# A change to a kernel

A Trainium2 kernel in raw Bass. Each change is traced through the code before it is run; then its result is given, and at the end why.

## The inputs

From the reference program:

~~~python
kernel_name = 'mk_conv_attn_hybrid_d2_conv_nchw128_c48a10'
~~~

The reference program's inputs, by name, type and shape:

~~~text
x: float32 [4, 128, 64, 64]
L0_conv_norm_w: float32 [128]
L0_conv_norm_b: float32 [128]
L0_conv_Wq: float32 [128, 128]
L0_conv_bq: float32 [128]
L0_conv_Wk: float32 [128, 128]
L0_conv_bk: float32 [128]
L0_conv_Wv: float32 [128, 128]
L0_conv_bv: float32 [128]
L0_conv_Wo: float32 [128, 128]
L0_conv_bo: float32 [128]
L1_attn_W_kv: float32 [2048, 128]
L1_attn_q_proj: float32 [8, 128]
L1_ffn_router_w: float32 [128, 8]
L1_ffn_router_b: float32 [8]
L1_ffn_expert_w: float32 [8, 128, 128]
L1_ffn_expert_b: float32 [8, 128]
~~~

## The kernel

This version passes the check below. Parts that the changes do not touch are left out, as marked.

~~~python
from collections import namedtuple
from contextlib import ExitStack
import concourse.bass as bass
from concourse import mybir
F32 = mybir.dt.float32
F32R = mybir.dt.float32r
ALU = mybir.AluOpType
ACT = mybir.ActivationFunctionType
AX = mybir.AxisListType
ds = bass.ds
C = 128
BANK = 512
# ... lines 13 to 20 stand in the diff
    QT = QB // C
    NB = N // QB
    KT = N // C
    CK = N // BANK
    GT = BANK // C
    BLOCKS = B * NB
    TILES = BLOCKS * KT
    HALF = 2 * C
    QUAD = 32
    E = router_w.shape[1]
    HEADS = W_kv.shape[0] // (2 * C)
# ... lines 32 to 37 left out
    QRING = 3
    x_v = x.rearrange("b c h w -> b c (h w)")
# ... lines 40 to 47 stand in the diff
        kd_hi, kd_lo = sb("kd_hi", [C, N], F32R), sb("kd_lo", [C, N], F32R)
        v_hi, v_lo = sb("v_hi", [C, KT, C], F32R), sb("v_lo", [C, KT, C], F32R)
# ... lines 50 to 54 left out
        ident, gavg, center = both.ident, sb("gavg", [C, C]), sb("center", [C, C])
        kp, w_hi, w_lo = both.w, both.w[:, 0:4 * BANK], both.w[:, 4 * BANK:8 * BANK]
        ew, rwz, mc = both.ew[:].rearrange("p e c -> p (e c)"), both.rwz, both.mc
        rw, wsum = sb("rw", [C, router_w.shape[1]]), sb("wsum", [C, 2 * HEADS])
        wkv = kd[:, 0:4 * BANK].rearrange("p (x c) -> p x c", c=C)
        ewf, lsq = kd[:, 4 * BANK:6 * BANK], xb[:, 0, 0:4 * BANK].rearrange("p (b n) -> p b n", n=BANK)
        v_r, rs_r = kd[:, 6 * BANK:7 * BANK], kd[:, 7 * BANK:8 * BANK]
# ... lines 62 to 76 left out
        rinv = sb("rinv", [C, 2, QT])
        rb_sb = sb("rb_sb", [C, 2, QB])
        inv_d = nc.dram_tensor("inverse_rows", (BLOCKS, C * QT), F32, kind="Internal").ap()
        def psum(name, shape):
# ... lines 81 to 87 stand in the diff
        ec_pe, ec_act, sqa_act, mean_pe, m2_act, sqmean_pe, diff_dve, var_dve, ln_act, rs_act = (
            sem(n + "_0") for n in ("ec_pe", "ec_act", "sqa_act", "mean_pe", "m2_act", "sqmean_pe", "diff_dve", "var_dve",
                                    "ln_act", "rs_act"))
        const_a, const_b = sem("const_a"), sem("const_b")
        wt_pe, wt_cp, wp_pe, wp_cp = sem("wt_pe"), sem("wt_cp"), sem("wp_pe"), sem("wp_cp")
        bn_done, gn_step, gn_tmp = sem("bn_done"), sem("gn_step"), sem("gn_tmp")
        gn_pe, gn_ln, gn_rs, h_done = sem("gn_pe"), sem("gn_ln"), sem("gn_rs"), sem("h_done")
        kp_pe, k_cp, k_cp32, k_diff, k_h, k_l = (sem(n) for n in ("kp_pe", "k_cp", "k_cp32", "k_diff", "k_h", "k_l"))
        vp_pe, v_h, v_l = sem("vp_pe"), sem("v_h"), sem("v_l")
        q_pe, q_h, q_l = sem("q_pe"), sem("q_h"), sem("q_l")
        m_pe, m_max, nm_done, sh_done = sem("m_pe"), sem("m_max"), sem("nm_done"), sem("sh_done")
        s_pe, exp_done, hi_done, lo_done, sum_done, pv_pe = (
            sem(n) for n in ("s_pe", "exp_done", "hi_done", "lo_done", "sum_done", "pv_pe"))
        den_h, den_l, den_pe, den_held, diag_sum, inv_done, inv_out, on_done, t_done = (
# ... lines 102 to 108 stand in the diff
        def at(g):
            n, t = divmod(g, KT)
# ... lines 111 to 119 left out
        def wrapped(g, place):
            n, t, b, i = at(g)
            if i == NB - 1 and b + 1 < B and t >= place and (t - place) % GT == 0:
                return b + 1, (t - place) // GT
# ... lines 124 to 131 stand in the diff
                sp.dma_start(t[:], d).then_inc(w_in, 16)
            for i, d in enumerate((norm_w, norm_b, bq, bk, bv, bo)):
                sp.dma_start(cols[:, i:i + 1], d.rearrange("(c o) -> c o", o=1)).then_inc(w_in, 16)
            for b in range(B):
                if b + 1 < B:
                    sp.wait_ge(x_in, 32 * (b + 1))
                    after(sp, t_out, 16 * b * NB)
                    for c in range(2):
                        sp.dma_start(xb[:, (b + 1) % 2, c * N // 2:(c + 1) * N // 2],
                                     x_v[b + 1, :, c * N // 2:(c + 1) * N // 2]).then_inc(x_in, 16)
                for i in range(NB):
                    n = b * NB + i
                    if n == W_AT - 1:
                        sp.wait_ge(k_l, B * CK)
                        sp.dma_start(wkv, W_kv.rearrange("(h d two) c -> d h two c", h=HEADS, two=2)).then_inc(wkv_in, 16)
                        sp.dma_start(ewf.rearrange("p (e c) -> p e c", c=C), expert_w.rearrange("e c d -> c e d")).then_inc(wkv_in, 16)
                        sp.dma_start(rw[:], router_w).then_inc(wkv_in, 16)
                    if n == L_AT - 1:
                        sp.wait_ge(q_pe, BLOCKS)
                        sp.wait_ge(t_out, 16 * n)
                        for m in range(2 * B):
                            u, a = divmod(m, B)
# ... lines 154 to 159 stand in the diff
                        for a in range(2):
                            sp.dma_start(both.rb[:, a, :], rs_d[0, a:a + 1, :].to_broadcast([C, QB])).then_inc(rb2_in, 16)
                    sp.wait_ge(inv_done, n + 1)
                    sp.dma_start(inv_d[n].rearrange("(p i) -> p i", i=QT), rinv[:, n % 2, :]).then_inc(inv_out, 16)
                    sp.wait_ge(inv_out, 16 * (n + 1))
                    after(sp, on_done, n - 1)
# ... lines 166 to 176 stand in the diff
            nc.gpsimd.memset(ones[:], 1.0).then_inc(const_b, 1)
            nc.gpsimd.memset(ones_r[:].bitcast(F32), 1.0).then_inc(const_b, 1)
# ... lines 179 to 188 left out
            def key_low(b, c):
                pool.wait_ge(k_h, b * CK + c + 1)
                sl = slice(c * BANK, (c + 1) * BANK)
                nc.gpsimd.tensor_tensor(kd_lo[:, sl], kd[:, sl], kd_hi[:, sl].bitcast(F32), ALU.subtract).then_inc(k_l, 1)
            def low(g):
# ... lines 194 to 196 left out
                nc.gpsimd.tensor_tensor(p_lo[:, r, :], pf[:, r, :], p_hi[:, r, :].bitcast(F32), ALU.subtract).then_inc(lo_done, 1)
            def low_den(n):
                pool.wait_ge(den_h, n + 1)
                nc.gpsimd.tensor_tensor(den_lo[:], den[:], den_hi[:].bitcast(F32), ALU.subtract).then_inc(den_l, 1)
            def difference(c):
                pool.wait_ge(k_cp32, c + 1)
                first, second = slice(c * BANK, c * BANK + HALF), slice(c * BANK + HALF, (c + 1) * BANK)
                if c == 0:
                    nc.gpsimd.tensor_copy(kd[:, first], k32[:, 0, 0:HALF])
                else:
                    nc.gpsimd.tensor_tensor(kd[:, first], k32[:, c % 2, 0:HALF], k32[:, 1 - c % 2, HALF:BANK], ALU.subtract)
                nc.gpsimd.tensor_tensor(kd[:, second], k32[:, c % 2, HALF:BANK], k32[:, c % 2, 0:HALF],
                                        ALU.subtract).then_inc(k_diff, 1)
# ... lines 210 to 214 left out
            nc.gpsimd.memset(mc[:], 1.0 / C).then_inc(cst, 1)
            nc.gpsimd.memset(rwz[:], 0.0).then_inc(cst, 1)
            for g in range(TILES + 1):
                if g >= 1:
                    low(g - 1)
                if KT <= g < TILES and g % KT == 3:
# ... lines 221 to 228 stand in the diff
                    pe.wait_ge(q_l, (b - 1) * NB + NB - 1)
                    pe.wait_ge(den_held, (b - 1) * NB + NB - 3)
                pe.matmul(pj_ps[:, 0:2], gavg[:], mom[:], start=True, stop=True).then_inc(gn_pe, 1)
            def project_q(n):
# ... lines 233 to 247 left out
                if n == E_AT + 2:
                    pe.wait_ge(ec_act, 3)
                s = n % NB
                pe.matmul(pj_ps[:], wq[:], hn[:, s * QB:(s + 1) * QB], start=True, stop=True).then_inc(q_pe, 1)
            def project_k(b, c):
# ... lines 253 to 265 left out
                pe.matmul(dst, wk[:], hn[:, c * BANK:(c + 1) * BANK], start=True, stop=True).then_inc(kp_pe, 1)
            def project_v(b, c):
# ... lines 268 to 277 left out
                for i in range(GT):
                    kt = c * GT + i
                    mm = pe.matmul(pj_ps[:, i * C:(i + 1) * C], hn[:, kt * C:(kt + 1) * C], wvo[:], start=True, stop=True)
                mm.then_inc(vp_pe, 1)
            def turn_weights(g):
# ... lines 283 to 287 left out
                for i in range(GT):
                    mm = pe.transpose(pj_ps[:, i * C:(i + 1) * C], wkv[:, g * GT + i, :], ident[:])
                mm.then_inc(wt_pe2, 1)
            def center_experts(g):
# ... lines 292 to 295 left out
                else:
                    pe.wait_ge(ec_act, g)
                if g < 2:
                    pe.matmul(pj_ps[:], center[:], ewf[:, g * BANK:(g + 1) * BANK], start=True, stop=True).then_inc(ec_pe, 1)
                else:
                    pe.matmul(pj_ps[:, 0:E], center[:], rw[:], start=True, stop=True).then_inc(ec_pe, 1)
            def token_means():
# ... lines 303 to 305 left out
                for a in range(B):
                    mm = pe.matmul(pj_ps[QUAD * a:QUAD * (a + 1), :], mc[:], both.tp[:, a, :], start=True, stop=True)
                mm.then_inc(mean_pe, 1)
            def token_square_means():
                pe.wait_ge(m2_act, 1)
                pe.wait_ge(sqa_act, B)
                for a in range(B):
                    mm = pe.matmul(pj_ps[QUAD * a:QUAD * (a + 1), :], mc[:], lsq[:, a, :], start=True, stop=True)
# ... lines 314 to 352 left out
            def denominators(n):
# ... lines 354 to 369 left out
                else:
                    pe.wait_ge(sum_done, (n + 1) * KT)
                    for i in range(QT):
                        mm = pe.matmul(pj_ps[:, i:i + 1], den[:, i * C:(i + 1) * C], ones[:, 0:1], start=True, stop=True)
                    mm.then_inc(den_pe, 1)
            pe.wait_ge(w_in, 160)
# ... lines 376 to 393 left out
            for g in range(TILES + LAG):
# ... lines 395 to 401 left out
                if g < TILES:
# ... lines 403 to 418 left out
                    if n == L_AT and t == 13:
                        token_square_means()
# ... lines 421 to 428 stand in the diff
                nc.scalar.activation(q_hi[:, n % QRING, :], pj_ps[:], ACT.Identity, bias=bqc).then_inc(q_h, 1)
            def hold_k(b, c):
# ... lines 431 to 434 left out
                nc.scalar.activation(kp[:, c * BANK:(c + 1) * BANK], src, ACT.Identity, bias=bkc).then_inc(k_cp, 1)
                after(act, k_diff, b * CK + c)
                nc.scalar.activation(k32[:, c % 2, :], src, ACT.Identity, bias=bkc).then_inc(k_cp32, 1)
            def high_k(b, c):
# ... lines 439 to 441 left out
                sl = slice(c * BANK, (c + 1) * BANK)
# ... lines 443 to 472 left out
            def normalise(b, c):
# ... lines 474 to 476 left out
                nc.scalar.activation(hn[:, c * BANK:(c + 1) * BANK], xb[:, b % 2, c * BANK:(c + 1) * BANK], ACT.Identity,
                                     bias=gb[:], scale=ga[:]).then_inc(h_done, 1)
            def high_weights(g):
                act.wait_ge(wt_pe2, g + 1)
                act.wait_ge(m_pe, TILES)
                nc.scalar.copy(w_hi[:, g * BANK:(g + 1) * BANK], pj_ps[:]).then_inc(wt_hi, 1)
            def hold_experts(g):
                act.wait_ge(ec_pe, g + 1)
                if g < 2:
                    nc.scalar.copy(ew[:, g * BANK:(g + 1) * BANK], pj_ps[:]).then_inc(ec_act, 1)
                else:
                    act.wait_ge(cst, 2)
                    nc.scalar.copy(rwz[:, 0:E], pj_ps[:, 0:E]).then_inc(ec_act, 1)
            def square_tokens(a):
                act.wait_ge(tp_in, 16 * 2 * B)
                act.wait_ge(t_out, 16 * (B - 1) * NB)
                nc.scalar.activation(lsq[:, a, :], both.tp[:, a, :], ACT.Square).then_inc(sqa_act, 1)
# ... lines 494 to 496 left out
            def token_scale(part):
# ... lines 498 to 500 left out
                else:
                    act.wait_ge(ln_act, 1)
                    nc.scalar.activation(rs_r, rs_r, ACT.Exp, scale=-0.5).then_inc(rs_act, 1)
# ... lines 504 to 522 left out
            for g in range(TILES + 1):
# ... lines 524 to 528 left out
                if g < TILES:
# ... lines 530 to 553 left out
                    if i == NB - 3 and b + 1 < B:
                        if t == 14:
# ... lines 556 to 563 stand in the diff
                                               in1=q_hi[:, n % QRING, :].bitcast(F32), op0=ALU.add,
                                               op1=ALU.subtract).then_inc(q_l, 1)
            def difference(b, c):
# ... lines 567 to 569 left out
                first, second = slice(c * BANK, c * BANK + HALF), slice(c * BANK + HALF, (c + 1) * BANK)
                if c == 0:
                    nc.vector.tensor_scalar(kd[:, first], src[:, 0:HALF], bkc, None, ALU.add)
                else:
                    nc.vector.scalar_tensor_tensor(out=kd[:, first], in0=src[:, 0:HALF], scalar=bkc,
                                                   in1=k32[:, 1 - c % 2, HALF:BANK], op0=ALU.add, op1=ALU.subtract)
                nc.vector.scalar_tensor_tensor(out=kd[:, second], in0=src[:, HALF:BANK], scalar=bkc,
                                               in1=k32[:, c % 2, 0:HALF], op0=ALU.add, op1=ALU.subtract).then_inc(k_diff, 1)
            def low_v(b, c):
                dve.wait_ge(v_h, b * CK + c + 1)
                dst = slice(c * GT, (c + 1) * GT)
                nc.vector.tensor_tensor(v_lo[:, dst, :].rearrange("p a c -> p (a c)"), pj_ps[:],
                                        v_hi[:, dst, :].rearrange("p a c -> p (a c)").bitcast(F32),
                                        ALU.subtract).then_inc(v_l, 1)
# ... lines 584 to 607 left out
            def inverse(n):
# ... lines 609 to 614 left out
                nc.vector.tensor_tensor(blocks, pj_ps[:].rearrange("p (i c) -> p i c", i=QT),
                                        ident[:].unsqueeze(1).to_broadcast([C, QT, C]), ALU.mult).then_inc(den_held, 1)
# ... lines 617 to 620 left out
            def finish(n):
                b, i = divmod(n, NB)
                dve.wait_ge(pv_pe, (n + 1) * KT)
                dve.wait_ge(rb_in[n % 2], 16 * (n // 2 + 1))
# ... lines 625 to 632 left out
            def moments(b, c):
                if c == 0 and b:
                    dve.wait_ge(x_in, 32 * (b + 1))
# ... lines 636 to 652 left out
            def scale_shift(b):
# ... lines 654 to 658 left out
                nc.vector.tensor_tensor(gb[:], gnb, gtmp[:], ALU.subtract).then_inc(gn_step, 1)
# ... lines 660 to 668 left out
            def low_weights(g):
                dve.wait_ge(wt_hi, g + 1)
                cols = slice(g * BANK, (g + 1) * BANK)
                nc.vector.tensor_tensor(w_lo[:, cols], pj_ps[:], w_hi[:, cols].bitcast(F32), ALU.subtract).then_inc(wt_lo, 1)
            def token_variance():
                dve.wait_ge(sqmean_pe, 1)
                dve.wait_ge(m2_act, 1)
                nc.vector.tensor_tensor(v_r, pj_ps[:], v_r, ALU.subtract).then_inc(diff_dve, 1)
                dve.wait_ge(diff_dve, 1)
                nc.vector.tensor_scalar(v_r, v_r, 0.0, None, ALU.max).then_inc(var_dve, 1)
            dve.wait_ge(x_in, 32)
# ... lines 680 to 694 left out
            for g in range(TILES + 1):
# ... lines 696 to 700 left out
                if g < TILES:
# ... lines 702 to 725 left out
                    if i == NB - 3 and b + 1 < B:
                        if t == 10:
                            channel_moments(b + 1)
                        if t == 13:
                            group_variance(b + 1)
# ... lines 731 to 738 stand in the diff
    E = router_w.shape[1]
    TOK = BANK
    SUPERS = N // TOK
    NBLK = B * SUPERS
    TT = TOK // C
    QUAD = 32
    GRP = TT * B
    V_LAG, F_LAG, G_LAG, X_LAG = 5, 11, 4, 6
    FREE = NBLK - (F_LAG - V_LAG) - 1
    STEPS = NBLK + F_LAG
    NP, NV, NX = 8, 9, 7
    HALF = HEADS // 2
    YP, YC = 6, (2, 5)
    PAIRS = E // 2
# ... lines 753 to 756 left out
    gates_d = nc.dram_tensor("gate_rows", (SUPERS, B, E, TOK), F32, kind="Internal").ap()
    rows_d = nc.dram_tensor("weight_rows", (SUPERS, B * 2, HALF, TOK), F32, kind="Internal").ap()
    with ExitStack() as ctx:
        def sb(name, shape, dt=F32):
            return ctx.enter_context(nc.sbuf_tensor(name, shape, dt))
# ... lines 762 to 768 stand in the diff
        ebf = sb("ebf", [C, C])
        eb_hi, eb_lo = sb("eb_hi", [C, B, C], F32R), sb("eb_lo", [C, B, C], F32R)
        qcol = sb("qcol", [C, HEADS])
        qz = sb("qz", [C, HEADS, QUAD + 7])
        ez = sb("ez", [C, QUAD])
        rbias = sb("rbias", [C, E])
# ... lines 775 to 785 stand in the diff
        carry = sb("carry", [C, B, HEADS])
        xg = sb("xg", [C, 2, 2, TOK])
        gb = sb("gate_b", [C, 2, HALF, TOK])
        m_r, e_r, u_r, b_r = (sb(n, [C, TOK]) for n in ("m_r", "e_r", "u_r", "b_r"))
        v_r = sb("v_r", [C, TOK])
        l_sb = sb("l_sb", [C, TOK])
        var2, rst2 = sb("var2", [C, GRP]), sb("rst2", [C, GRP])
        msq2 = sb("msq2", [C, GRP])
        top1, top2, place1, place2, share, gap = (sb(n, [C, GRP]) for n in ("top1", "top2", "place1", "place2", "share", "gap"))
# ... lines 795 to 805 stand in the diff
        b_in = [sem(f"b_in{i}") for i in range(3)]
        rb_in = [sem(f"rb_in{i}") for i in range(2)]
        w_in, rows_out, rs_out = (sem(n) for n in ("w_in", "rows_out", "rs_out"))
        cst0, cst1, cst2, cst3 = (sem(n) for n in ("cst0", "cst1", "cst2", "cst3"))
        sqa_act, mean_pe, m2_act, sqmean_pe, diff_dve, var_dve, ln_act, rs_act = (
            sem(n) for n in ("sqa_act", "mean_pe", "m2_act", "sqmean_pe", "diff_dve", "var_dve", "ln_act", "rs_act"))
        xf_pool, xh_act, xl_pool = sem("xf_pool"), sem("xh_act"), sem("xl_pool")
        k_pe, k_act, s_pe = sem("k_pe"), sem("k_act"), sem("s_pe")
        m_dve, d_dve, e_act, u_dve, ri_dve, b_dve = (
            sem(n) for n in ("m_dve", "d_dve", "e_act", "u_dve", "ri_dve", "b_dve"))
        v_pe, v_act, a_act, z_dve, y_dve, y_pool, t2_dve = (
            sem(n) for n in ("v_pe", "v_act", "a_act", "z_dve", "y_dve", "y_pool", "t2_dve"))
        sqb_act, lg_pe, lg_act, lt_pe = sem("sqb_act"), sem("lg_pe"), sem("lg_act"), sem("lt_pe")
        var2_dve, msq2_act, ln2_act, rst2_act, gate, th_act = (
            sem(n) for n in ("var2_dve", "msq2_act", "ln2_act", "rst2_act", "gate", "th_act"))
        gt_pe, gt_act, gr_act, gr_out, xg_pool, xg_dve, x_pe, out_dve = (
# ... lines 822 to 828 stand in the diff
        def place(i):
            s, b = divmod(i, B)
            return s, b, slice(s * TOK, (s + 1) * TOK)
        def stage(i):
            return 0 <= i < NBLK
        def value_bank(v, h):
            return v_ps[:, (v * HEADS + h) % 3, :]
# ... lines 836 to 839 left out
        def sum_bank(f):
            return v_ps[:, 0, :] if spare_bank(f) else mo_ps[:]
        def expert_slot(e):
            return X_LAG + min(e, E - 2)
        def turned():
            return st_ps[:].rearrange("p (g r) -> p g r", r=QUAD)
# ... lines 846 to 856 left out
        def twice(t):
            return t.unsqueeze(1).to_broadcast([C, 2, TOK])
        def rows_at(j):
            return j // B - 1 if j % B == 0 and 0 <= j // B - 1 < SUPERS else None
        def norm1_at(j, r):
            return j // B + 1 if j % B == r and j // B + 1 < SUPERS else None
# ... lines 863 to 870 stand in the diff
                sp.dma_start(tp[:, i % NP, :], t_dram[:, b * N + s * TOK:b * N + (s + 1) * TOK]).then_inc(tp_in[i % NP], 16)
            def load_v(i):
                s, b, cols = place(i)
                if i >= NV:
                    sp.wait_ge(t_out[i % NV], 16 * (i // NV))
                sp.dma_start(tv[:, i % NV, :], t_dram[:, b * N + s * TOK:b * N + (s + 1) * TOK]).then_inc(tv_in[i % NV], 16)
            def store(i):
                s, b, cols = place(i)
                sp.wait_ge(out_dve, i + 1)
                sp.dma_start(out_v[b, :, cols], tv[:, i % NV, :]).then_inc(t_out[i % NV], 16)
            def norm_rows(s):
                sp.wait_ge(rs_act, s)
                for b in range(B):
                    sp.dma_start(rs_d[s, b:b + 1, :], v_r[QUAD * b:QUAD * b + 1, :]).then_inc(rs_out, 16)
            def norm_spread(i):
# ... lines 886 to 888 left out
                sp.dma_start(rb[:, i % 2, :], rs_d[s, b:b + 1, :].to_broadcast([C, TOK])).then_inc(rb_in[i % 2], 16)
            def weight_rows(s):
                sp.wait_ge(b_dve, s + 1)
                for g in range(4):
                    sp.dma_start(rows_d[s, :, g, :], b_r[QUAD * g:QUAD * g + 2 * B, :]).then_inc(rows_out, 16)
            def weight_spread(i, j):
# ... lines 895 to 901 left out
                sp.dma_start(bq[:, q % 3, :, :].rearrange("p g n -> p (g n)"),
                             src.to_broadcast([C, HALF * TOK])).then_inc(b_in[q % 3], 16)
            def gate_rows(s):
                sp.wait_ge(gr_act, s + 1)
                for b in range(B):
                    sp.dma_start(gates_d[s, b, :, :], l_sb[QUAD * b:QUAD * b + E, :]).then_inc(gr_out, 16)
            def gate_spread(i, j):
# ... lines 909 to 911 left out
                    sp.wait_ge(xg_pool, pool_gated(i - 1, 2 * j + 1))
                    after(sp, xg_dve, vector_gated(i - 1, 2 * j + 1))
# ... lines 914 to 924 stand in the diff
                    weight_spread(v + 1, 0)
                if stage(v + 1):
                    load_v(v + 1)
                if stage(k + NP):
                    load_p(k + NP)
                if j % B == 2 and j // B + 1 < SUPERS:
# ... lines 931 to 936 stand in the diff
                    weight_rows(rows_at(j))
                if stage(v + 1) and j % B == 0:
# ... lines 939 to 943 left out
                if stage(f + 1):
                    if (f + 1) % B == 0:
                        gate_rows((f + 1) // B)
# ... lines 947 to 954 stand in the diff
                after(pool, xh_act, i)
                after(pool, xl_pool, i)
# ... lines 957 to 962 stand in the diff
                pool.wait_ge(gb_in[p // 2], 16 * (f + 1))
                after(pool, x_pe, f * E + 2 * p - 2)
                if p == 0:
                    pool.wait_ge(t2_dve, f + 1)
                nc.gpsimd.tensor_tensor(xg[:, p % 2, :, :], gate_pair(f, p), twice(tv[:, f % NV, :]), ALU.mult).then_inc(xg_pool, 1)
# ... lines 968 to 978 left out
            def carried(v, half):
                s, b, cols = place(v)
# ... lines 981 to 987 stand in the diff
            nc.gpsimd.memset(late[:], 1.0).then_inc(cst1, 1)
            nc.gpsimd.memset(ones[:], 1.0).then_inc(cst1, 1)
            pool.wait_ge(cst1, 3)
# ... lines 991 to 1003 stand in the diff
                        gated(*pair)
# ... lines 1005 to 1013 left out
                    if stage(k + 1) and h == 5:
# ... lines 1015 to 1022 stand in the diff
                    after(pe, tp_in[i % NP], 16 * (i // NP))
                    mm = pe.matmul(st_ps[QUAD * b:QUAD * (b + 1), :], mc[:], tp[:, i % NP, :], start=True, stop=True)
                mm.then_inc(mean_pe, 1)
            def square_mean(s):
                pe.wait_ge(m2_act, s)
                pe.wait_ge(sqa_act, B * s)
                for b in range(B):
                    mm = pe.matmul(st_ps[QUAD * b:QUAD * (b + 1), :], mc[:], sq[:, b, :], start=True, stop=True)
                mm.then_inc(sqmean_pe, 1)
            def logits(s):
# ... lines 1033 to 1035 left out
                if s == 0:
                    pe.wait_ge(cst3, 4)
                for b in range(B):
                    pe.matmul(st_ps[QUAD * b:QUAD * (b + 1), :], rwz[:], tv[:, (s * B + b) % NV, :], start=True, stop=False)
                for b in range(B):
                    mm = pe.matmul(st_ps[QUAD * b:QUAD * (b + 1), :], ez[:], sq[:, b, :], start=False, stop=True)
                mm.then_inc(lg_pe, 1)
            def turn_logits(s):
                pe.wait_ge(lg_act, s + 1)
                for c in range(TT):
                    mm = pe.transpose(st_ps[:, c * C:(c + 1) * C], l_sb[:, c * C:(c + 1) * C], ident[:])
                mm.then_inc(lt_pe, 1)
            def turn_gates(s):
                pe.wait_ge(gate, GATE * s + GATE)
                for c in range(TT):
                    mm = pe.transpose(st_ps[:, c * C:(c + 1) * C],
                                      g32[:, c * B:(c + 1) * B, :].rearrange("p b r -> p (b r)"), ident[:])
                mm.then_inc(gt_pe, 1)
# ... lines 1054 to 1065 left out
            def row_sums(k, half):
# ... lines 1067 to 1070 left out
                if k == 0 and half == 0:
                    pe.wait_ge(cst3, 1)
                for g in range(4):
                    h = HALF * half + g
                    r = half + 2 * b
                    mm = pe.matmul(row_ps[QUAD * g:QUAD * (g + 1), :], qz[:, h, 7 - r:7 - r + QUAD], sk[:, h, :],
                                   start=(b == 0 and half == 0), stop=(b == B - 1 and half == 1))
                if b == B - 1 and half == 1:
                    mm.then_inc(s_pe, 1)
            def expert_bias(f):
                s, b, cols = place(f)
                if spare_bank(f):
                    pe.wait_ge(y_dve, NBLK * HEADS)
                after(pe, out_dve, f - 1 if f > FREE else f)
                pe.wait_ge(gt_act, s + 1)
                pe.matmul(sum_bank(f), eb_hi[:, b, :], gt[:], start=True, stop=False)
                pe.matmul(sum_bank(f), eb_lo[:, b, :], gt[:], start=False, stop=False)
            def expert(f, e):
# ... lines 1089 to 1093 left out
                pe.matmul(sum_bank(f), ew[:, e, :], xg[:, p % 2, side, :], start=False, stop=(e == E - 1)).then_inc(x_pe, 1)
            for j in range(STEPS + 1):
                k, v, f = j, j - V_LAG, j - F_LAG
                for h in range(HEADS):
# ... lines 1098 to 1115 left out
                    for e in range(E):
                        if stage(f) and expert_slot(e) == h:
                            expert(f, e)
                        if stage(f - 1) and expert_slot(e) == h + HEADS:
# ... lines 1120 to 1127 stand in the diff
                after(act, lg_pe, min(s - 3, SUPERS))
                nc.scalar.activation(sq[:, b, :], tp[:, i % NP, :], ACT.Square).then_inc(sqa_act, 1)
            def square_of_mean(s):
                act.wait_ge(mean_pe, s)
                after(act, rs_out, 16 * B * (s - 1))
                nc.scalar.activation(v_r[:], st_ps[:], ACT.Square).then_inc(m2_act, 1)
            def norm_scale(s):
# ... lines 1135 to 1139 left out
                nc.scalar.activation(v_r[:], v_r[:], ACT.Exp, scale=-0.5).then_inc(rs_act, 1)
# ... lines 1141 to 1150 left out
            def old_weight(v, h):
# ... lines 1152 to 1154 left out
                nc.scalar.activation(ay[:, h, :], bq[:, q % 3, h % HALF, :], ACT.Identity, bias=ones[:],
                                     scale=-1.0).then_inc(a_act, 1)
            def square_out(s, b):
                act.wait_ge(t2_dve, s * B + b + 1)
                act.wait_ge(sqmean_pe, min(s + 3, SUPERS - 1))
                nc.scalar.activation(sq[:, b, :], tv[:, (s * B + b) % NV, :], ACT.Square).then_inc(sqb_act, 1)
            def hold_logits(s):
                act.wait_ge(lg_pe, s + 1)
                after(act, gr_out, 16 * B * s)
                nc.scalar.copy(l_sb[:], st_ps[:]).then_inc(lg_act, 1)
            def token_mean_square(s):
                act.wait_ge(lt_pe, s + 1)
                nc.scalar.activation(msq2[:].unsqueeze(2), turned()[:, :, E:E + 1], ACT.Square).then_inc(msq2_act, 1)
# ... lines 1168 to 1173 left out
            def hold_gates(s):
                act.wait_ge(gt_pe, s + 1)
                act.wait_ge(lt_pe, s + 1)
                nc.scalar.copy(l_sb[:], st_ps[:]).then_inc(gr_act, 1)
                after(act, x_pe, (B * s - 1) * E + 1)
                nc.scalar.copy(gt[:], st_ps[:]).then_inc(gt_act, 1)
            nc.scalar.preload_act_table_set("silu_and_others")
            high(0)
            for j in range(STEPS):
                k, v, f = j, j - V_LAG, j - F_LAG
                for h in range(HEADS):
# ... lines 1185 to 1216 left out
                    if norm2_at(j, 2) is not None and h == 4:
                        s = norm2_at(j, 2)
                        act.wait_ge(gate, GATE * s + 15)
# ... lines 1220 to 1227 stand in the diff
                nc.vector.tensor_tensor(v_r[:], st_ps[:], v_r[:], ALU.subtract).then_inc(diff_dve, 1)
                dve.wait_ge(diff_dve, s)
                nc.vector.tensor_scalar(v_r[:], v_r[:], 0.0, None, ALU.max).then_inc(var_dve, 1)
            def maxima(s):
                dve.wait_ge(s_pe, s + 1)
                after(dve, d_dve, s)
                nc.vector.tensor_tensor_scan(m_r[:], row_ps[:], zeros[:], LOWEST if s == 0 else m_r[:, TOK - 1:TOK],
                                             ALU.max, ALU.add).then_inc(m_dve, 1)
            def shifted(s):
                dve.wait_ge(m_dve, s + 1)
                after(dve, b_dve, s)
                nc.vector.tensor_tensor(e_r[:], row_ps[:], m_r[:], ALU.subtract).then_inc(d_dve, 1)
            def sums(s):
                dve.wait_ge(e_act, s + 1)
                after(dve, ri_dve, s)
                nc.vector.tensor_tensor_scan(u_r[:], e_r[:], zeros[:], 0.0 if s == 0 else u_r[:, TOK - 1:TOK],
# ... lines 1244 to 1251 left out
            def weigh(v, h):
# ... lines 1253 to 1256 left out
                nc.vector.tensor_tensor(zv, bq[:, q % 3, h % HALF, :], zv, ALU.mult).then_inc(z_dve, 1)
# ... lines 1258 to 1265 left out
            def residual(v):
                dve.wait_ge(y_pool, v * YP + YP)
                dve.wait_ge(tv_in[v % NV], 16 * (v // NV + 1))
                tt = tv[:, v % NV, :]
                nc.vector.scalar_tensor_tensor(out=tt, in0=acc[:, 0, :], scalar=1.0 / HEADS, in1=tt, op0=ALU.mult,
                                               op1=ALU.add).then_inc(t2_dve, 1)
            def gated(f, p):
                dve.wait_ge(gb_in[p // 2], 16 * (f + 1))
                dve.wait_ge(x_pe, f * E + 2 * p - 2)
                dve.wait_ge(t2_dve, f + 1)
                nc.vector.tensor_tensor(xg[:, p % 2, :, :], gate_pair(f, p), twice(tv[:, f % NV, :]), ALU.mult).then_inc(xg_dve, 1)
            def output(f):
                dve.wait_ge(x_pe, f * E + E)
                tt = tv[:, f % NV, :]
                nc.vector.tensor_tensor(tt, sum_bank(f), tt, ALU.add).then_inc(out_dve, 1)
            def token_variance(s):
                x = turned()
                dve.wait_ge(msq2_act, s + 1)
                nc.vector.tensor_tensor(var2[:].unsqueeze(2), x[:, :, E + 1:E + 2], msq2[:].unsqueeze(2),
                                        ALU.subtract).then_inc(gate, 1)
                dve.wait_ge(gate, GATE * s + 1)
                nc.vector.tensor_scalar(var2[:], var2[:], 0.0, None, ALU.max).then_inc(var2_dve, 1)
            def gates(s, slot):
                def ready(k):
                    dve.wait_ge(gate, GATE * s + k)
                def wide(a):
                    return a[:].unsqueeze(2).to_broadcast([C, GRP, E])
                x = turned()
                lg, work = x[:, :, 0:E], x[:, :, 2 * E:3 * E]
                lates = late[:].unsqueeze(1).to_broadcast([C, GRP, E])
# ... lines 1296 to 1305 left out
                if slot == 0:
# ... lines 1307 to 1309 left out
                    nc.vector.tensor_tensor(lg, lg, rbias[:].unsqueeze(1).to_broadcast([C, GRP, E]),
# ... lines 1311 to 1320 left out
                if slot == 2:
                    nc.vector.tensor_tensor(gap[:], top1[:], top2[:], ALU.subtract).then_inc(gate, 1)
                    ready(14)
                    nc.vector.tensor_tensor(work, pick1[:], pick2[:], ALU.subtract).then_inc(gate, 1)
                if slot == 4:
                    dve.wait_ge(clr, 1)
# ... lines 1327 to 1331 left out
                    nc.vector.tensor_tensor(x[:, :, E:2 * E], work, pick2[:], ALU.add).then_inc(gate, 1)
                    ready(19)
                    nc.vector.tensor_tensor(g32[:, :, 0:E], x[:, :, E:2 * E], wide(rst2), ALU.mult).then_inc(gate, 1)
                if slot == 4:
                    ready(20)
                    hi, lo = g32[:, :, E:2 * E], g32[:, :, 3 * E:4 * E]
# ... lines 1338 to 1358 stand in the diff
                        gated(*pair)
                    if stage(f - 1) and h == expert_slot(E - 1) - HEADS:
# ... lines 1361 to 1378 left out
                        residual(v - 1)
                    if norm2_at(j, 1) is not None and h == 6:
# ... lines 1381 to 1386 stand in the diff
    t_dram = nc.dram_tensor("tokens", (C, B * H * W), F32, kind="Internal").ap()
    rs_d = nc.dram_tensor("norm_rows", (H * W // BANK, B, BANK), F32, kind="Internal").ap()
    with ExitStack() as ctx:
        def sb(name, shape, dt=F32):
            return ctx.enter_context(nc.sbuf_tensor(name, shape, dt))
        experts = router_w.shape[1]
# ... lines 1393 to 1402 stand in the diff
_OUTS = [((4, 128, 64, 64), 'float32')]
def kernel(**inputs):
# ... lines 1405 to 1421 left out
~~~

## The check

Each version is built for the chip and then run in the instruction-level simulator with its race detector on. The run must end, and the outputs must be finite and agree with the reference within bounds. A version can fail by a data race, a semaphore race, a deadlock, NaN or inf, wrong values, a read of memory that it has not written, or a refusal by the build. The simulator fills memory that was never written with NaN and refuses most reads of bytes that still belong to an earlier tile. The race detector takes semaphore waits and drains, with what follows from them, as order. Queue order serves between TensorE's matmuls and transposes, except in the row-tile case below; on another engine it does not order a compute instruction's write after an earlier compute instruction's read, whatever the distance. It also counts as data races, when nothing orders them, two engines on one PSUM bank and 32-partition quadrant, reads included; two matmuls from different row tiles of one tiling mode into one bank and quadrant; and two Pool instructions in which different Q7 cores both read or both write the same 16 partitions, the cores being counted from each operand's start partition. A wait on an engine's compute instruction covers its earlier compute instructions. Most reads of SBUF or PSUM bytes last written under another tensor's name are refused, padding included.

## Change 1, to the kernel above

~~~diff
--- before.py
+++ after.py
@@ -13,8 +13,10 @@
 GROUPS = 32
 EPS = 1e-5
 Both = namedtuple("Both", "tp rb ident w ew rwz mc")
+First = namedtuple("First", "sync gpsimd tensor scalar vector tok_out tp_in rb_in ec_act rs_act")
+Second = namedtuple("Second", "sync gpsimd tensor scalar vector constants queries")
 def softmax_attention(nc, x, norm_w, norm_b, Wq, bq, Wk, bk, Wv, bv, Wo, bo, W_kv, router_w, expert_w, t_dram, rs_d,
-                      both, tok_out):
+                      both, sem):
     B, _, H, W = x.shape
     N = H * W
     QB = BANK
@@ -40,8 +42,6 @@
     with ExitStack() as ctx:
         def sb(name, shape, dt=F32):
             return ctx.enter_context(nc.sbuf_tensor(name, shape, dt))
-        def sem(name):
-            return ctx.enter_context(nc.semaphore(name))
         xb = sb("xb", [C, 2, N])
         hn, k32 = both.tp[:].rearrange("p a n -> p (a n)"), both.rb
         kd = sb("kd", [C, N])
@@ -81,7 +81,7 @@
             return ctx.enter_context(nc.psum_tensor(name, shape, F32))
         s_ps, m_ps, om_ps = psum("s_ps", [C, 2, BANK]), psum("m_ps", [C, 2, BANK]), psum("om_ps", [C, 2, BANK])
         sum_ps, pj_ps = psum("sum_ps", [C, BANK]), psum("pj_ps", [C, BANK])
-        w_in, x_in, t_out = sem("w_in"), sem("x_in"), tok_out
+        w_in, x_in, t_out = sem("w_in"), sem("x_in"), sem("tok_out")
         wkv_in, tp_in, rs_out, rb2_in = sem("wkv_in0"), sem("tp_in_first"), sem("rs_out0"), sem("rb_in_first")
         cst, ctr, wsum_done, wc_done, wt_pe2, wt_hi, wt_lo = (
             sem(n) for n in ("cst", "ctr", "wsum_done", "wc_done", "wt_pe2", "wt_hi0", "wt_lo0"))
@@ -102,7 +102,6 @@
             sem(n) for n in ("den_h", "den_l", "den_pe", "den_held", "diag_sum", "inv_done", "inv_out", "on_done", "t_done"))
         rb_in = [sem(f"rb_in{i}") for i in range(2)]
         BN = CK + 3
-        block = ctx.enter_context(nc.Block())
         def after(eng, s, count):
             if count > 0:
                 eng.wait_ge(s, count)
@@ -124,8 +123,7 @@
             if i == 0 and b > 0 and t + KT >= place and (t + KT - place) % GT == 0 and (t + KT - place) // GT < CK:
                 return b, (t + KT - place) // GT
             return None
-        @block.sync
-        def _(sp):
+        def run_sync(sp, constants):
             for c in range(2):
                 sp.dma_start(xb[:, 0, c * N // 2:(c + 1) * N // 2], x_v[0, :, c * N // 2:(c + 1) * N // 2]).then_inc(x_in, 16)
             for t, d in ((wq, Wq), (wk, Wk), (wv, Wv), (wo, Wo)):
@@ -154,6 +152,7 @@
                             sp.dma_start(both.tp[:, m, :], t_dram[:, a * N + u * QB:a * N + (u + 1) * QB]).then_inc(tp_in, 16)
                     if n == L_AT:
                         sp.wait_ge(rs_act, 1)
+                        constants(sp)
                         for a in range(B):
                             sp.dma_start(rs_d[0, a:a + 1, :], rs_r[QUAD * a:QUAD * a + 1, :]).then_inc(rs_out, 16)
                         sp.wait_ge(rs_out, 16 * B)
@@ -166,11 +165,8 @@
                     sp.dma_start(rb_sb[:, n % 2, :], inv_d[n:n + 1, :].to_broadcast([C, QB])).then_inc(rb_in[n % 2], 16)
                     sp.wait_ge(t_done, n + 1)
                     sp.dma_start(t_dram[:, n * QB:(n + 1) * QB], xb[:, b % 2, i * QB:(i + 1) * QB]).then_inc(t_out, 16)
-            sp.wait_ge(tp_in, 16 * 2 * B)
-            sp.wait_ge(rb2_in, 32)
             sp.wait_ge(t_out, 16 * BLOCKS)
-        @block.gpsimd
-        def _(pool):
+        def run_gpsimd(pool):
             nc.gpsimd.memset(ident[:], 0.0).then_inc(const_a, 1)
             nc.gpsimd.memset(gavg[:], float(GROUPS) / C).then_inc(const_a, 1)
             nc.gpsimd.memset(epsc[:], EPS).then_inc(const_b, 1)
@@ -221,8 +217,7 @@
                     low_den(g // KT - 1)
                 if g < TILES and wrapped(g, GT + 2) is not None:
                     key_low(*wrapped(g, GT + 2))
-        @block.tensor
-        def _(pe):
+        def run_tensor(pe):
             def group_means(b):
                 pe.wait_ge(gn_step, b * 4 + 1)
                 if b:
@@ -421,8 +416,7 @@
                     if i == NB - 3 and t == 12 and b + 1 < B:
                         group_means(b + 1)
             denominators(BLOCKS - 1)
-        @block.scalar
-        def _(act):
+        def run_scalar(act):
             def high_q(n):
                 act.wait_ge(q_pe, n + 1)
                 after(act, s_pe, (n - QRING + 1) * KT)
@@ -556,8 +550,7 @@
                             group_scale(b + 1)
                         if t >= KT - CK:
                             normalise(b + 1, t - (KT - CK))
-        @block.vector
-        def _(dve):
+        def run_vector(dve, queries):
             def low_q(n):
                 dve.wait_ge(q_h, n + 1)
                 nc.vector.scalar_tensor_tensor(out=q_lo[:, n % QRING, :], in0=pj_ps[:], scalar=bqc,
@@ -731,8 +724,10 @@
                         if t == 15:
                             scale_shift(b + 1)
             inverse(BLOCKS - 1)
+            queries(dve)
             finish(BLOCKS - 1)
-def scan_attention_and_experts(nc, t_dram, rs_d, both, tok_out, q_proj, router_w, router_b, expert_b, out):
+        return First(run_sync, run_gpsimd, run_tensor, run_scalar, run_vector, t_out, tp_in, rb2_in, ec_act, rs_act)
+def scan_attention_and_experts(nc, t_dram, rs_d, both, first, all_sem, q_proj, router_w, router_b, expert_b, out):
     B, _, H, W = out.shape
     N = H * W
     HEADS = q_proj.shape[0]
@@ -762,7 +757,7 @@
         def psum(name, shape):
             return ctx.enter_context(nc.psum_tensor(name, shape, F32))
         def sem(name):
-            return ctx.enter_context(nc.semaphore(name))
+            return all_sem(name + "_2")
         w_hi, w_lo = (both.w[:, 4 * BANK * k:4 * BANK * (k + 1)].rearrange("p (h w c) -> p h w c", h=HEADS, w=2) for k in range(2))
         ew, tp, rb = both.ew, both.tp, both.rb
         rwz, mc, ident = both.rwz, both.mc, both.ident
@@ -775,11 +770,11 @@
         late = sb("late", [C, E])
         zeros = sb("zeros", [C, TOK])
         epsc, ones = sb("epsc1", [C, 1]), sb("ones", [C, 1])
-        tv = sb("tv", [C, NV, TOK])
         xf = sb("xf", [C, TOK])
         xh, xl = sb("xh", [C, NX, TOK], F32R), sb("xl", [C, NX, TOK], F32R)
         sq = sb("sq", [C, B, TOK])
         sk = sb("sk", [C, HEADS, TOK])
+        tv = sb("tv", [C, NV, TOK])
         bq = sb("bq", [C, 3, HALF, TOK])
         ay = sb("ay", [C, HEADS, TOK])
         acc = sb("acc", [C, 2, TOK])
@@ -795,11 +790,11 @@
         pick1, pick2 = sb("pick1", [C, GRP, E]), sb("pick2", [C, GRP, E])
         g32 = sb("g32", [C, GRP, QUAD])
         gt = sb("gt", [C, TOK], F32R)
-        v_ps = psum("v_ps", [C, 3, BANK])
         k_ps = psum("k_ps", [C, 2, BANK])
         row_ps = psum("row_ps", [C, BANK])
+        st_ps = psum("st_ps", [C, BANK])
         mo_ps = psum("mo_ps", [C, BANK])
-        st_ps = psum("st_ps", [C, BANK])
+        v_ps = psum("v_ps", [C, 3, BANK])
         tp_in = [sem(f"tp_in{i}") for i in range(NP)]
         tv_in = [sem(f"tv_in{i}") for i in range(NV)]
         t_out = [sem(f"t_out{i}") for i in range(NV)]
@@ -822,7 +817,6 @@
             sem(n) for n in ("gt_pe", "gt_act", "gr_act", "gr_out", "xg_pool", "xg_dve", "x_pe", "out_dve"))
         gb_in = [sem(f"gb_in{i}") for i in range(2)]
         clr = sem("clr")
-        block = ctx.enter_context(nc.Block())
         def after(eng, s, count):
             if count > 0:
                 eng.wait_ge(s, count)
@@ -863,8 +857,14 @@
         def norm2_at(j, r):
             s = (j - (9 if r == 1 else 10)) // B
             return s if j % B == r and 0 <= s < SUPERS else None
-        @block.sync
-        def _(sp):
+        def constants(sp):
+            sp.dma_start(qcol[:], q_proj.rearrange("h d -> d h"), allow_slow_non_contiguous=True).then_inc(w_in, 16)
+            sp.dma_start(rbias[:], router_b.rearrange("(o e) -> o e", o=1).to_broadcast([C, E])).then_inc(w_in, 16)
+        def queries(dve):
+            dve.wait_ge(cst2, 1)
+            dve.wait_ge(w_in, 16 * 2)
+            nc.vector.tensor_copy(qz[:, :, 7:8].rearrange("p h o -> p (h o)"), qcol[:]).then_inc(cst3, 1)
+        def run_sync(sp):
             def load_p(i):
                 s, b, cols = place(i)
                 after(sp, xf_pool, i - NP + 1)
@@ -914,11 +914,6 @@
                 sp.dma_start(gb[:, j, :, :].rearrange("p e n -> p (e n)"),
                              gates_d[s, b:b + 1, HALF * j:HALF * (j + 1), :].rearrange("o e n -> o (e n)")
                              .to_broadcast([C, HALF * TOK])).then_inc(gb_in[j], 16)
-            sp.dma_start(qcol[:], q_proj.rearrange("h d -> d h"), allow_slow_non_contiguous=True).then_inc(w_in, 16)
-            sp.dma_start(rbias[:], router_b.rearrange("(o e) -> o e", o=1).to_broadcast([C, E])).then_inc(w_in, 16)
-            sp.wait_ge(cst0, 1)
-            for r in range(8):
-                sp.dma_start(ebf[16 * r + E:16 * r + 2 * E, :], expert_b).then_inc(w_in, 16)
             for j in range(STEPS + 1):
                 k, v, f = j, j - V_LAG, j - F_LAG
                 if stage(v + 1) and j % B != 0:
@@ -931,6 +926,10 @@
                     norm_rows(j // B + 1)
                 if stage(k + 2):
                     norm_spread(k + 2)
+                if j == 0:
+                    sp.wait_ge(cst0, 1)
+                    for r in range(8):
+                        sp.dma_start(ebf[16 * r + E:16 * r + 2 * E, :], expert_b).then_inc(w_in, 16)
                 if stage(f):
                     gate_spread(f, 1)
                 if rows_at(j) is not None:
@@ -947,8 +946,7 @@
                     gate_spread(f + 1, 0)
             for r in range(NV):
                 sp.wait_ge(t_out[r], 16 * len(range(r, NBLK, NV)))
-        @block.gpsimd
-        def _(pool):
+        def run_gpsimd(pool):
             def scaled(i):
                 after(pool, tp_in[i % NP], 16 * (i // NP))
                 after(pool, rb_in[i % 2], 16 * (i // 2))
@@ -957,6 +955,8 @@
                 nc.gpsimd.tensor_tensor(xf[:], tp[:, i % NP, :], rb[:, i % 2, :], ALU.mult).then_inc(xf_pool, 1)
             def low(i):
                 pool.wait_ge(xh_act, i + 1)
+                if i < 3:
+                    pool.wait_ge(first.tok_out, 16 * (NBLK - 2 + i))
                 nc.gpsimd.tensor_tensor(xl[:, i % NX, :], xf[:], xh[:, i % NX, :].bitcast(F32),
                                         ALU.subtract).then_inc(xl_pool, 1)
             def gated(f, p):
@@ -981,7 +981,12 @@
                 lo = HALF * half
                 nc.gpsimd.tensor_copy(carry[:, b, lo:lo + HALF],
                                       ay[:, lo:lo + HALF, TOK - 1:TOK].rearrange("p h o -> p (h o)")).then_inc(y_pool, 1)
+            pool.wait_ge(first.rs_act, 1)
+            pool.wait_ge(first.tp_in, 16 * NP)
+            pool.wait_ge(first.rb_in, 32)
+            pool.wait_ge(first.tok_out, 16 * (NBLK - 3))
             scaled(0)
+            nc.gpsimd.memset(qz[:], 0.0).then_inc(cst2, 1)
             nc.gpsimd.memset(ebf[:], 0.0).then_inc(cst0, 1)
             low(0)
             nc.gpsimd.memset(epsc[:], EPS).then_inc(cst1, 1)
@@ -991,13 +996,13 @@
             for e in range(E):
                 nc.gpsimd.memset(late[:, e:e + 1], float(E - e))
             nc.gpsimd.memset(zeros[:], 0.0).then_inc(cst2, 1)
-            nc.gpsimd.memset(qz[:], 0.0).then_inc(cst2, 1)
             nc.gpsimd.memset(ez[:], 0.0).then_inc(cst2, 1)
             nc.gpsimd.memset(eb_hi[:].bitcast(F32), 0.0).then_inc(cst2, 1)
             nc.gpsimd.memset(eb_lo[:].bitcast(F32), 0.0).then_inc(cst2, 1)
-            nc.gpsimd.memset(g32[:], 0.0).then_inc(clr, 1)
             for j in range(STEPS + 1):
                 k, v = j, j - V_LAG
+                if j == 3:
+                    nc.gpsimd.memset(g32[:], 0.0).then_inc(clr, 1)
                 for h in range(HEADS):
                     pair = pair_at(j, h)
                     if pair is not None and not by_vector(*pair):
@@ -1015,8 +1020,7 @@
                         low(k + 1)
                     if stage(v) and h == 7:
                         add_heads(v, 2)
-        @block.tensor
-        def _(pe):
+        def run_tensor(pe):
             def mean(s):
                 for b in range(B):
                     i = s * B + b
@@ -1120,8 +1124,7 @@
                             expert(f - 1, e)
                     if norm2_at(j, 2) is not None and h == 6:
                         turn_gates(norm2_at(j, 2))
-        @block.scalar
-        def _(act):
+        def run_scalar(act):
             def square_in(s, b):
                 i = s * B + b
                 after(act, tp_in[i % NP], 16 * (i // NP))
@@ -1220,8 +1223,7 @@
                         nc.scalar.activation(share[:], gap[:], ACT.Tanh, scale=0.5).then_inc(th_act, 1)
                     if norm2_at(j, 2) is not None and h == 6:
                         hold_gates(norm2_at(j, 2))
-        @block.vector
-        def _(dve):
+        def run_vector(dve):
             def variance(s):
                 dve.wait_ge(sqmean_pe, s)
                 dve.wait_ge(m2_act, s)
@@ -1338,21 +1340,24 @@
                     nc.vector.tensor_copy(hi.bitcast(F32R), x[:, :, E:2 * E]).then_inc(gate, 1)
                     ready(21)
                     nc.vector.tensor_tensor(lo, x[:, :, E:2 * E], hi, ALU.subtract).then_inc(gate, 1)
-            dve.wait_ge(cst2, 5)
-            dve.wait_ge(w_in, 16 * 10)
-            nc.vector.tensor_copy(qz[:, :, 7:8].rearrange("p h o -> p (h o)"), qcol[:]).then_inc(cst3, 1)
-            for b in range(B):
-                rows = slice(QUAD * b, QUAD * (b + 1))
-                nc.vector.tensor_copy(eb_hi[rows, b, :], ebf[rows, :]).then_inc(cst0, 1)
-            dve.wait_ge(cst0, 1 + B)
-            for b in range(B):
-                rows = slice(QUAD * b, QUAD * (b + 1))
-                mm = nc.vector.tensor_tensor(eb_lo[rows, b, :], ebf[rows, :], eb_hi[rows, b, :].bitcast(F32), ALU.subtract)
-            mm.then_inc(cst3, 1)
-            nc.vector.tensor_copy(rwz[:, E:E + 1], mc[:, 0:1]).then_inc(cst3, 1)
-            nc.vector.tensor_copy(ez[:, E + 1:E + 2], mc[:, 0:1]).then_inc(cst3, 1)
+            def bias_parts():
+                dve.wait_ge(cst2, 5)
+                dve.wait_ge(w_in, 16 * 10)
+                dve.wait_ge(first.ec_act, 3)
+                for b in range(B):
+                    rows = slice(QUAD * b, QUAD * (b + 1))
+                    nc.vector.tensor_copy(eb_hi[rows, b, :], ebf[rows, :]).then_inc(cst0, 1)
+                dve.wait_ge(cst0, 1 + B)
+                for b in range(B):
+                    rows = slice(QUAD * b, QUAD * (b + 1))
+                    mm = nc.vector.tensor_tensor(eb_lo[rows, b, :], ebf[rows, :], eb_hi[rows, b, :].bitcast(F32), ALU.subtract)
+                mm.then_inc(cst3, 1)
+                nc.vector.tensor_copy(rwz[:, E:E + 1], mc[:, 0:1]).then_inc(cst3, 1)
+                nc.vector.tensor_copy(ez[:, E + 1:E + 2], mc[:, 0:1]).then_inc(cst3, 1)
             for j in range(STEPS + 1):
                 v, f = j - V_LAG, j - F_LAG
+                if j == 2:
+                    bias_parts()
                 for h in range(HEADS):
                     pair = pair_at(j, h)
                     if pair is not None and by_vector(*pair):
@@ -1381,6 +1386,7 @@
                         token_variance(norm2_at(j, 1))
                     if norm2_at(j, 2) is not None:
                         gates(norm2_at(j, 2), h)
+        return Second(run_sync, run_gpsimd, run_tensor, run_scalar, run_vector, constants, queries)
 def hybrid_layers(nc, x, norm_w, norm_b, Wq, bq, Wk, bk, Wv, bv, Wo, bo, W_kv, q_proj, router_w, router_b,
                   expert_w, expert_b, out):
     B, _, H, W = x.shape
@@ -1393,10 +1399,32 @@
         both = Both(tp=sb("tp", [C, 8, BANK]), rb=sb("rb", [C, 2, BANK]), ident=sb("ident", [C, C]),
                     w=sb("w_both", [C, H * W], F32R),
                     ew=sb("ew", [C, experts, C]), rwz=sb("rwz", [C, 32]), mc=sb("mc", [C, 32]))
-        tok_out = ctx.enter_context(nc.semaphore("tok_out"))
-        softmax_attention(nc, x, norm_w, norm_b, Wq, bq, Wk, bk, Wv, bv, Wo, bo, W_kv, router_w, expert_w, t_dram, rs_d,
-                          both, tok_out)
-        scan_attention_and_experts(nc, t_dram, rs_d, both, tok_out, q_proj, router_w, router_b, expert_b, out)
+        def sem(name):
+            return ctx.enter_context(nc.semaphore(name))
+        first = softmax_attention(nc, x, norm_w, norm_b, Wq, bq, Wk, bk, Wv, bv, Wo, bo, W_kv, router_w, expert_w, t_dram,
+                                  rs_d, both, sem)
+        second = scan_attention_and_experts(nc, t_dram, rs_d, both, first, sem, q_proj, router_w, router_b, expert_b, out)
+        block = ctx.enter_context(nc.Block())
+        @block.sync
+        def _(sp):
+            first.sync(sp, second.constants)
+            second.sync(sp)
+        @block.gpsimd
+        def _(pool):
+            first.gpsimd(pool)
+            second.gpsimd(pool)
+        @block.tensor
+        def _(pe):
+            first.tensor(pe)
+            second.tensor(pe)
+        @block.scalar
+        def _(act):
+            first.scalar(act)
+            second.scalar(act)
+        @block.vector
+        def _(dve):
+            first.vector(dve, second.queries)
+            second.vector(dve)
 _INS = ['x', 'L0_conv_norm_w', 'L0_conv_norm_b', 'L0_conv_Wq', 'L0_conv_bq', 'L0_conv_Wk', 'L0_conv_bk',
         'L0_conv_Wv', 'L0_conv_bv', 'L0_conv_Wo', 'L0_conv_bo', 'L1_attn_W_kv', 'L1_attn_q_proj',
         'L1_ffn_router_w', 'L1_ffn_router_b', 'L1_ffn_expert_w', 'L1_ffn_expert_b']
~~~

### Trace

**Step 1. Hunks in order.**
- The `First` and `Second` tuples appear. `softmax_attention` takes a semaphore maker, drops its own block, and its five engine bodies become functions that are returned.
- `t_out` is now `sem("tok_out")`. The first SP body calls `constants(sp)` at `n == L_AT`, and its tail loses the `tp_in` and `rb2_in` waits.
- The DVE body calls `queries(dve)` before the last `finish`.
- The second part's semaphores gain "_2". `tv` moves after `sk`. The PSUM order becomes `k_ps`, `row_ps`, `st_ps`, `mo_ps`, `v_ps`.
- The `qcol` and `rbias` loads move into `constants`, the `qz` copy into `queries`, and the `ebf` loads to j = 0.
- `low(i)` waits `first.tok_out` for i < 3. The Pool prologue waits `rs_act`, `tp_in`, `rb_in` and `tok_out`. `qz` is cleared earlier, `g32` at j = 3.
- `bias_parts` runs at j = 2. One Block runs both parts on each engine, so the barrier between them goes.

**Step 2. Does freed space matter?** Both `ExitStack`s close before the Block emits code, so the second part's tensors lie over the first's. Each reused byte needs semaphore order from old use to new. The semaphores come from the outer stack, so all stay distinct, and "_2" keeps the names apart.

**Step 3. PSUM.** First part: `s_ps` 0–1, `m_ps` 2–3, `om_ps` 4–5, `sum_ps` 6, `pj_ps` 7. Second part: `k_ps` 0–1, `row_ps` 2, `st_ps` 3, `mo_ps` 4, `v_ps` 5–7. Can PE write `k_ps` while ACT still exponentiates `s_ps`? ACT's queue runs its whole first part before `high(0)`. A PE projection of chunk 0 needs `xh`, and a wait on that ACT instruction covers ACT's earlier reads. `row_ps` and `st_ps` lie over `m_ps`, whose users end before the last exponentials. Bank 5 may hold the output of block 31 until DVE runs `finish(31)`, but values first go through at j = 5, after rows that DVE produces later on its own queue. The exact lines of the value matmul are left out; the dependency through `d_dve` is enough for that order.

**Step 4. Does `queries` deadlock?** DVE waits `cst2 >= 1` and `w_in >= 32` before `finish(31)`. Pool gives `cst2` after `scaled(0)`, which needs `rs_act`, 128 on `tp_in`, 32 on `rb_in` and 464 on `tok_out`. 464 is 29 stores, n = 0 to 28, none needing `finish(31)`. The `rb_in` loads are issued at `n == L_AT`, before SP waits `inv_done` for that block. `qz` is cleared before `low(0)`, so the 480 wait cannot hold it back. SP issues `constants` before its wait on `t_done`. No cycle.

**Step 5. Is `w_in` ambiguous?** It gets two loads in `constants` and eight `ebf` loads later. Can an `ebf` load meet DVE's wait for 32? SP's second body starts after `sp.wait_ge(t_done, n + 1)` for n = 31; `t_done` 32 comes from `finish(31)`, behind `queries` on DVE. So the `ebf` loads follow that wait. Then 160 in `bias_parts` is all ten. Closed by the position of `queries`. The first `cst2` increment is likewise the `qz` memset, with Pool's later memsets behind it.

**Step 6. SBUF reuse.** `xb` occupies 32 KiB, if first at the base. In the second part `xh` and `xl` are 14 KiB each, and the constants before them take roughly 8 to 10 KiB. `xl` therefore lies across the upper half of `xb`, where b = 3 blocks i = 5, 6, 7 sit near 26–32 KiB. `low(0)`, `low(1)` and `low(2)` wait for 16·30, 16·31 and 16·32, which covers these blocks. `sq` and `sk` fall over `kd` and `kd_hi`; the `rs_r` rows there are read out before `rb_in` reaches 32. PE's reads of `kd_hi` precede the exponentials that precede ACT's second part. `tv` falls later and is loaded only after SP's `sp.wait_ge(t_out, 16 * BLOCKS)`.

**Step 7. Which stores can satisfy the `tok_out` waits?** All 32 stores increment the one semaphore by 16. In the last trips SP runs:
- n = 30: `inv_done` 31, row store, row load, `t_done` 31, store 30.
- n = 31: `inv_done` 32, row store, `inv_out` wait, row load, `t_done` 32, store 31, then a wait for 512.

Nothing printed between store 30 and store 31 waits for `t_out`. The chain to `t_done` 32 goes through `pv_pe`, `rb_in[1]` and `queries`, and none of those carries the completion of store 30. `queries` sits behind `cst2`, which Pool gives after only 464.

At `low(1)` Pool does `pool.wait_ge(first.tok_out, 16 * 31)`, 496. Stores 0–29 give 480. The remaining 16 may come from store 30 or, in part or whole, from store 31 if both are in flight. The Trainium skill's DMA page states that two DMAs on one queue are not ordered in completion, and warns that two in flight sharing a semaphore can pass a wait before the earlier one has landed.

**Step 8. Could another wait close it?** The `sp.wait_ge(t_out, 16 * n)` at `n == L_AT - 1` comes before store n. With `L_AT` at most 31, needed for SP's `n == L_AT` branch, it covers stores through 29 at most. It may order the 464 and 480 waits; the value of `L_AT` is left out. It never covers store 30 before store 31. Pool's second-part progress does not gate `finish(31)` beyond `cst2`, so 496 stays open.

**Step 9. Remaining places.** `bias_parts` waits `cst2` 5: `qz`, `zeros`, `ez`, `eb_hi`, `eb_lo` are five. `first.ec_act` 3 orders ACT's writes to `rwz`. `g32` keeps its `clr` signal and its users come after j = 9. Operands are of the old kinds.

**Step 10. Weighing.** Banks, constants and the start of the second part look carefully ordered. The weak point is the partial count on `tok_out`: stores 30 and 31 can both meet 496. The second part's per-slot semaphores show the ordering a shared count lacks. A semaphore race is forecast first. The doubt is whether the detector takes DMAs of one queue as completing in order.

Verdict before the run: it fails with a semaphore race (chance of passing: 39 in 100).

### Result

The version passed the check.

## Why change 1 passed

A near version failed with a data race:

~~~text
RaceCondition: Single-core race (core 0)
WRITE(g32) without proper synchronization with prior op READ(rinv) that updates inv_out to 512, but this WRITE only waited on inv_out >= 496. The prior op is SDMA packets on HWDGE queue of SP (qSPDynamicHW) engines 0,1,2,3,4,5,6,7,8,9,10,11,12,13,14,15 (#130 on engine 0).
Prior Instruction I-315 :  SP DMACopy wait:S[inv_done]>=32 out=[dt.float32@inverse_rows_set+15872:[[4, 128], [1, 4]]] in=[dt.float32@rinv_set+4:[[8, 128], [1, 4]]] queue=qSPDynamicHW mode=Copy oob_is_err=True cce_op=AluOpType.bypass single_packet=False ant_dge_precooked=True  update:S[inv_out]+=16
[cut]
~~~

From that version to this one:

~~~diff
--- before.py
+++ after.py
@@ -1000,7 +1000,8 @@
             nc.gpsimd.memset(eb_hi[:].bitcast(F32), 0.0).then_inc(cst2, 1)
             nc.gpsimd.memset(eb_lo[:].bitcast(F32), 0.0).then_inc(cst2, 1)
-            nc.gpsimd.memset(g32[:], 0.0).then_inc(clr, 1)
             for j in range(STEPS + 1):
                 k, v = j, j - V_LAG
+                if j == 3:
+                    nc.gpsimd.memset(g32[:], 0.0).then_inc(clr, 1)
                 for h in range(HEADS):
                     pair = pair_at(j, h)
~~~

The two parts now share one Block, so `g32` can take bytes of a freed first-part tensor while that tensor's last DMA still reads them. The message names the pair: the write of `g32` against I-315, which copies `rinv` to `inverse_rows` and raises `inv_out` to 512, while Pool was covered only to 496. In the near version the memset stood in Pool's prologue. Before it Pool had waited on `first.tok_out` only to 480, plus `first.rb_in` and others.

Moving the memset to `if j == 3:` puts it after `low(2)`, which runs at j = 1 and waits `first.tok_out` for 16 * (32 - 2 + 2) = 512. That needs store 31, which SP issues only after `sp.wait_ge(inv_out, 16 * (n + 1))` with n = 31, that is 512. So the read of `rinv` has ended before Pool clears the bytes. The deciding rule comes from the check and the message: semaphore waits, with what follows from them, are the order. In the kernel before the change each part had its own Block, and the barrier between them, with SP's tail wait, kept the parts apart.

On a chip. No chip run of this version is shown, and a pass in the simulator leaves that open.

The trace in hindsight. Step 7 went wrong: "none of those carries the completion of store 30" skipped the `inv_out` wait that it had itself listed. Store 30 is issued before the row store of n = 31, and SP waits for that row store's full 512 before store 31. The message shows that row store on engines 0 to 15. The Trainium skill's DMA page says an increment lands only after every earlier write from its SDMA engine, across queues. So store 30 has landed before store 31 is issued, and 496 cannot be met by store 31 in its place. Whether the detector reasons this way is not run; the passing version has no such fault by that rule.

Step 8's "496 stays open" falls with it, and so does step 10's "stores 30 and 31 can both meet 496", on which the verdict rested. Step 9 passed `g32` on its `clr` signal and late users, and never asked whose bytes the memset overwrites or why it had moved to j = 3. The wait in `low(2)` was printed.

To carry over. When the barrier between two phases that reuse SBUF is removed, check each early clear against the last DMA read of the freed bytes, and find the wait ahead of it that covers that DMA. Before calling a shared DMA count ambiguous, look for a full wait on another DMA of the same queue, issued between the two on all the same engines.
